# A change to a kernel

A Trainium2 kernel in Tile. Each change is traced through the code before it is run; then its result is given, and at the end why.

## The inputs

From the reference program:

~~~python
kernel_name = 'mk_gnn_ffn_d1_gnn_r8_8d9202'
~~~

The reference program's inputs, by name, type and shape:

~~~text
x: float32 [6250, 256]
src: int32 [206250]
dst: int32 [206250]
L0_gnn_W: float32 [256, 256]
L0_gnn_b: float32 [256]
L0_gnn_prelu_a: float32 [256]
L0_ffn_Wr: float32 [256, 8]
L0_ffn_br: float32 [8]
L0_ffn_W1: float32 [8, 256, 512]
L0_ffn_b1: float32 [8, 512]
L0_ffn_W2: float32 [8, 512, 256]
L0_ffn_b2: float32 [8, 256]
L0_ffn_gamma: float32 [256]
L0_ffn_beta: float32 [256]
~~~

## The kernel

This version passes the check below. Parts that the changes do not touch are left out, as marked.

~~~python
import itertools
import math
from contextlib import ExitStack
import concourse.bass as bass
import concourse.tile as tile
from concourse import mybir
from concourse.bass import ds
from concourse.masks import make_identity
from concourse._compat import with_exitstack
F32 = mybir.dt.float32
BF16 = mybir.dt.bfloat16
F32R = mybir.dt.float32r
F16 = mybir.dt.float16
I32 = mybir.dt.int32
I16 = mybir.dt.int16
AF = mybir.ActivationFunctionType
OP = mybir.AluOpType
AX = mybir.AxisListType
# ... lines 19 to 21 left out
P = 128
FAR = 16383
LN_EPS = 1e-5
# ... lines 25 to 29 left out
def gnn_moe_kernel(
    ctx: ExitStack,
    tc: tile.TileContext,
    x: bass.AP,
    src: bass.AP,
    dst: bass.AP,
    gnn_w: bass.AP,
    gnn_b: bass.AP,
    prelu_a: bass.AP,
    wr: bass.AP,
    br: bass.AP,
    w1: bass.AP,
    b1: bass.AP,
    w2: bass.AP,
    b2: bass.AP,
    gamma: bass.AP,
    beta: bass.AP,
    out: bass.AP,
):
    nc = tc.nc
    N, D = x.shape
    (E,) = src.shape
    NE, _, FF = w1.shape
    NT = -(-N // P)
    ND = D // P
    NF = FF // P
    NCH = -(-E // P)
    NSB = -(-NCH // P)
    NPAD = NT * P
    NC = -(-NPAD // (2 * P))
    NPR = NC * P
    PK = 2 * NT
# ... lines 62 to 74 stand in the diff
    GE = GC * P
    NQ = 14
    NGT = (NT - 4) * QT // (NQ + QT)
    NDT = NT - NGT
    G0 = NDT - 1 - -(-NGT * NQ // QT)
    GM = -(-GC // NQ)
    assert E >= GE and NQ > QT and G0 >= 2
    const = ctx.enter_context(tc.tile_pool(name="const", bufs=1))
    big = ctx.enter_context(tc.tile_pool(name="big", bufs=1))
    main = ExitStack()
    wide = main.enter_context(tc.tile_pool(name="wide", bufs=1))
    ap = main.enter_context(tc.tile_pool(name="ap", bufs=1))
    slots = main.enter_context(tc.tile_pool(name="slots", bufs=1))
    op2 = main.enter_context(tc.tile_pool(name="oh", bufs=2))
    dram = ctx.enter_context(tc.tile_pool(name="dram", bufs=1, space=bass.MemoryType.DRAM))
    def rows_of(i):
        return min(P, N - i * P)
    def node_rows(i):
        r = rows_of(i)
        return [(0, i * P, r)] + ([(r, 0, P - r)] if r < P else [])
    def bcast_row(pool, v, name, eng):
        t = pool.tile([P, v.shape[0]], F32, name=name)
# ... lines 97 to 109 stand in the diff
    bad_i = big.tile([P, 1], I32, name="bad_i")
    mean2 = big.tile([P, NT], F32, name="mean2")
# ... lines 112 to 118 stand in the diff
    g_first = big.tile([P, NGT], F32, name="g_first")
    g_at = big.tile([P, NGT], I32, name="g_at")
    x1_d = dram.tile([NPAD, D], F32, name="x1_d")
    hp2 = [None] * NB_T
    pk_d = dram.tile([NSB * P * P, 2], F32, name="pk_d")
    ident_r = const.tile([P, P], F32R, name="ident_r")
    ident = ident_r.bitcast(F32)
    ident_b = const.tile([P, P], BF16, name="ident_b")
    iota_f = const.tile([P, P], F32, name="iota_f")
    ones = const.tile([P, P], F32, name="ones")
    acc = const.tile([P, D], F32, name="acc")
    back = const.tile([P, NE], F32, name="back")
    iota2 = wide.tile([P, P, 2], BF16, name="iota2")
    keyT = wide.tile([P, NPR], BF16, name="keyT")
    loT = wide.tile([P, NPR], BF16, name="loT")
    early = ap.tile([P, NT * P], F32, name="early", tag="a1")
    room = [0]
    def in_early(words, dtype):
        room[0] += words
        return early[:, room[0] - words : room[0]].bitcast(dtype)
    hk = []
    def h_room(i):
# ... lines 141 to 149 stand in the diff
    with ExitStack() as ph:
        ep = ph.enter_context(tc.tile_pool(name="ep", bufs=1))
        wp = ph.enter_context(tc.tile_pool(name="wp", bufs=1))
        xt_ = ph.enter_context(tc.tile_pool(name="xt_", bufs=2))
        ps_t = ph.enter_context(tc.tile_pool(name="ps_t", bufs=2, space=bass.MemoryType.PSUM))
        ps_h = ph.enter_context(tc.tile_pool(name="ps_h", bufs=2, space=bass.MemoryType.PSUM))
        ps_k = ph.enter_context(tc.tile_pool(name="ps_k", bufs=1, space=bass.MemoryType.PSUM))
        ps_c = ph.enter_context(tc.tile_pool(name="ps_c", bufs=1, space=bass.MemoryType.PSUM))
        fullb = E // (P * P)
        rest = E - fullb * P * P
        rrows, rcols = rest // P, rest % P
        edges = slots.tile([P, 2, NSB, P], I32, name="edges", tag="s1")
        def load_edges(t, v, pad, eng):
# ... lines 163 to 174 left out
            if rcols:
                eng.dma_start(
                    out=t[rrows : rrows + 1, fullb, :rcols],
                    in_=v[E - rcols : E].rearrange("(o e) -> o e", o=1),
                )
            return t
        xbs, x_two = {}, [None]
        def x_load(i):
            if i % 2 == 0:
                x_two[0] = slots.tile([P, 2, TB, D], F32, name="xb", tag=f"s{2 + i // 2}")
            xb = x_two[0][:, i % 2]
            full = min(TB, N // P - i * TB)
            r0 = i * TB * P
            nc.sync.dma_start(
                out=xb[:, :full, :],
                in_=x[r0 : r0 + full * P, :].rearrange("(t p) d -> p t d", p=P),
            )
            for t in range(full, TB):
# ... lines 193 to 203 stand in the diff
        nc.gpsimd.iota(g_i, pattern=[[1, NW], [NW, P]], base=0, channel_multiplier=0)
        g_h = in_early(NG // 2, F16)
        nc.vector.tensor_copy(g_h, g_i)
        mean_m = ep.tile([P, P], F32, name="mean_m")
        nc.vector.memset(mean_m, 1.0 / D)
        ones_b = ep.tile([P, 1], BF16, name="ones_b")
# ... lines 210 to 217 stand in the diff
        nc.gpsimd.memset(acc, 0.0)
        nc.gpsimd.memset(mean2[:, NT - 1 :], 0.0)
        nc.gpsimd.memset(rstd2[:, NT - 1 :], 0.0)
        gi = ep.tile([P, 2 * NGT + 1], I32, name="gi")
# ... lines 222 to 233 stand in the diff
        g_before = ep.tile([P, NGT], F32, name="g_before")
        nc.vector.tensor_scalar(g_before, gi[:, NGT : 2 * NGT], float(NDT), None, op0=OP.is_lt)
        g_part = ep.tile([P, 1], F32, name="g_part")
        nc.vector.tensor_copy(g_part, gi[:, 2 * NGT :])
# ... lines 238 to 254 stand in the diff
        w_c = w_sb
        for k in range(ND):
            nc.vector.tensor_tensor(w_c[:, k, :], w_sb[:, k, :], pw[:, 0], OP.subtract)
        pcnt = ps_c.tile([P, P], F32, name="pcnt")
        s_f = ep.tile([P, NSB], F32, name="s_f")
        cmps = [in_early(NG // 2, BF16) for _ in range(2)]
        nc.vector.tensor_scalar(
            s_f, dst_r[:, :, 0], 0.5, 1.0 / (2 * WP), op0=OP.add, op1=OP.mult
        )
        for b in range(NSB):
            cmp_ = cmps[b % 2]
            nc.vector.tensor_scalar(cmp_, g_h, s_f[:, b : b + 1], None, op0=OP.is_gt)
            for w in range(NW):
                nc.tensor.matmul(
# ... lines 269 to 277 stand in the diff
        pk = slots.tile([P, NSB, P, 2], F32, name="pk", tag="s0")
        hi_i = pk.bitcast(I32)[:, :, :, 1]
        pk_at = pk_d.rearrange("(b p e) f -> p b (e f)", p=P, e=P)
        for b in (slice(0, NSB // 2), slice(NSB // 2, NSB)):
            nc.vector.tensor_scalar(
                hi_i[:, b, :], src_r[:, b, :], 7, None, op0=OP.arith_shift_right
            )
            nc.vector.scalar_tensor_tensor(
                pk[:, b, :, 0], dst_r[:, b, :], float(NT), hi_i[:, b, :], op0=OP.mult, op1=OP.add
            )
            nc.vector.scalar_tensor_tensor(
                pk[:, b, :, 1], hi_i[:, b, :], float(-P), src_r[:, b, :],
                op0=OP.mult, op1=OP.add,
            )
            nc.sync.dma_start(
# ... lines 293 to 299 stand in the diff
        def h_step(m, between):
            if m < NH:
                nt = min(2, NT - 2 * m)
                pt = ps_t.tile([P, 2, ND, P], F32, name="pt")
                for t in range(nt):
                    i, at = divmod(2 * m + t, TB)
                    for k in range(ND):
                        nc.tensor.transpose(
                            pt[:, t, k, :], xbs[i][:, at, k * P : (k + 1) * P], ident
                        )
                xT = xt_.tile([P, 2, ND, P], F32, name="xT")
                nc.scalar.copy(xT[:, :nt], pt[:, :nt])
                turned[m] = nt, xT
            between()
            if m > 0:
                nt, xT = turned.pop(m - 1)
                p = ps_h.tile([P, 2, D], F32, name="p")
                for t in range(nt):
                    for k in range(ND):
                        nc.tensor.matmul(
# ... lines 320 to 326 stand in the diff
                h_step(m, between)
                n -= 1
            return n == 0
        st = ep.tile([P, NT, 6], F32, name="st")
# ... lines 331 to 337 stand in the diff
        wins, runs = {}, {}
        for w in range(NW):
            wins[w] = in_early(WE, I32)
            nc.gpsimd.indirect_dma_start(
# ... lines 342 to 371 stand in the diff
            if u * HG >= NDT * P // 2:
                return
            s = slice(u * HG, (u + 1) * HG)
            pair = []
            at, room_ = 0, unit().bitcast(BF16)
            for v, m in ((loT, P), (keyT, PK)):
                oh = room_[:, at : at + HG * m].rearrange("p (q m t) -> p q m t", m=m, t=2)
                at += HG * m
                nc.vector.tensor_tensor(
                    oh,
                    iota2[:, :m, :].unsqueeze(1).to_broadcast([P, HG // 2, m, 2]),
                    v[:, s].rearrange("p (q t) -> p q t", t=2).unsqueeze(2)
                    .to_broadcast([P, HG // 2, m, 2]),
                    OP.is_equal,
# ... lines 386 to 392 stand in the diff
            s = slice(w * WP, (w + 1) * WP)
            nc.vector.tensor_tensor(
                key, runs[w][:, :, :, 0], q_n[:, s].unsqueeze(2).to_broadcast([P, WP, P]),
                OP.subtract,
            )
        def turn_keys(w):
            key = kts.pop(w)
            s = slice(w * WP, (w + 1) * WP)
            lo = runs[w].rearrange("p j e f -> p j (e f)").bitcast(BF16)
            lo = lo.rearrange("p j (e f) -> p j e f", f=4)
            pks = [ps_k.tile([P, WP, P], BF16, name=f"pk{i}") for i in range(2)]
            for j in range(WP):
                nc.tensor.transpose(pks[0][:, j, :], key[:, j, :], ident_b)
            for j in range(WP):
                nc.tensor.transpose(pks[1][:, j, :], lo[:, j, :, 3], ident_b)
            for v, pk_ in ((keyT, pks[0]), (loT, pks[1])):
                nc.scalar.copy(
# ... lines 410 to 428 stand in the diff
        search(2)
# ... lines 430 to 502 stand in the diff
        br_bc = bcast_row(const, br, "br_bc", nc.sync)
        wr_sb = const.tile([P, ND, NE], F32, name="wr_sb")
        nc.sync.dma_start(out=wr_sb, in_=wr.rearrange("(k p) e -> p k e", p=P))
        np_ = main.enter_context(tc.tile_pool(name="np", bufs=3))
        sp_ = main.enter_context(tc.tile_pool(name="sp", bufs=2))
        gp = main.enter_context(tc.tile_pool(name="gp", bufs=6))
        og = main.enter_context(tc.tile_pool(name="og", bufs=2))
        ps_g = main.enter_context(tc.tile_pool(name="ps_g", bufs=1, space=bass.MemoryType.PSUM))
        ps_a = main.enter_context(tc.tile_pool(name="ps_a", bufs=4, space=bass.MemoryType.PSUM))
        ps_o = main.enter_context(tc.tile_pool(name="ps_o", bufs=3, space=bass.MemoryType.PSUM))
        BG = 4
        NBG = P // 2 // BG
        NHG = P // 2 // HG
        NBH = HG // BG
        tiles, pouts, xs, x1s = {}, {}, {}, {}
        def counts(n, b):
            if n >= NDT:
# ... lines 520 to 523 left out
            for i in range(BG):
                w = n * (P // 2) + b * BG + i
                oh_lo, oh_key = ohs[w // HG]
                q, t = divmod(w % HG, 2)
# ... lines 528 to 531 left out
            nc.scalar.copy(
# ... lines 533 to 535 left out
        def own(n):
            a = tiles[n][:, n, :]
            nc.vector.tensor_tensor(a, a.bitcast(F32), ident, OP.add)
        def sums(n, h0, h1):
            if h0 == 0:
                pouts[n] = ps_o.tile([P, 2, D], F32, name="po")
            for h in range(h0, h1):
                g = (n + 1 + h) % NT
                nc.tensor.matmul(
                    pouts[n].rearrange("p k d -> p (k d)"), tiles[n][:, g, :],
                    hp2[g // TB][:, g % TB].rearrange("p k d -> p (k d)"),
                    start=(h == 0), stop=(h == NT - 1),
                )
        def load(n, name="xs"):
            xs[n] = np_.tile([P, D], F32, name=name, bufs=3 if name == "xs" else 1)
            for p0, r0, r in node_rows(n):
                nc.sync.dma_start(out=xs[n][p0 : p0 + r, :], in_=x[r0 : r0 + r, :])
        def node(n):
# ... lines 554 to 557 left out
            nc.vector.scalar_tensor_tensor(
                x1, x1, dinv[:, n : n + 1], b_bc, op0=OP.mult, op1=OP.add
            )
            low = sp_.tile([P, D], F32, name="low")
            nc.vector.scalar_tensor_tensor(low, x1, 0.0, a_bc, op0=OP.min, op1=OP.mult)
            nc.vector.scalar_tensor_tensor(x1, x1, 0.0, low, op0=OP.max, op1=OP.add)
            nc.vector.tensor_tensor(x1, x1, xs.pop(n), OP.add)
            nc.sync.dma_start(out=x1_d[n * P : (n + 1) * P, :], in_=x1)
        def stat(n):
            x1 = x1s.pop(n)
            st = np_.tile([P, 6], F32, name="st2")
            mv = np_.tile([P, 2], F32, name="mv2")
            nc.vector.bn_stats(st, x1)
            nc.vector.bn_aggr(mv, st)
            r = rows_of(n)
            nc.vector.tensor_copy(mean2[:r, n : n + 1], mv[:r, 0:1])
            rs = rstd2[:, n : n + 1]
            nc.vector.tensor_scalar(rs[:r], mv[:r, 1:2], LN_EPS, None, op0=OP.add)
            nc.scalar.activation(rs[:r], rs[:r], AF.Sqrt)
            nc.vector.reciprocal(rs[:r], rs[:r])
            nc.vector.scalar_tensor_tensor(
                acc[:r], x1[:r], rs[:r], acc[:r], op0=OP.mult, op1=OP.add
            )
        def g_edges(g):
            if g >= NGT:
                return
            for v, t in ((src, g_src), (dst, g_dst)):
                nc.gpsimd.indirect_dma_start(
                    out=t[:, g, :], out_offset=None, in_=v.rearrange("(e o) -> e o", o=1),
                    in_offset=bass.IndirectOffsetOnAxis(ap=g_at[:, g : g + 1], axis=0),
                )
        def g_less(g):
            if g >= NGT:
                return
            nc.vector.scalar_tensor_tensor(
# ... lines 593 to 624 stand in the diff
                if j < NGT * GC:
                    g_rows[j] = gp.tile([P, 2 * D], F32R, name="rows")
                    nc.gpsimd.indirect_dma_start(
                        out=g_rows[j], out_offset=None, in_=hl_d,
                        in_offset=bass.IndirectOffsetOnAxis(
                            ap=g_src[:, j // GC, j % GC : j % GC + 1], axis=0
                        ),
                    )
        def g_chunks(q):
            g, r = divmod(q, NQ)
            return g, range(r * GC // NQ, (r + 1) * GC // NQ) if 0 <= g < NGT else ()
        def g_hot(q):
# ... lines 637 to 640 left out
            for i, c in enumerate(chunks):
                nc.scalar.activation(oh[:, i, :], iota_f, AF.Abs, bias=g_neg[:, g, c : c + 1])
            oh = oh[:, : len(chunks), :]
            nc.scalar.activation(oh, oh.bitcast(F32), AF.Relu, scale=-1.0, bias=1.0)
        def g_sums(q):
# ... lines 646 to 648 left out
            n = NDT + g
            if chunks[0] == 0:
                pouts[n] = ps_g.tile([P, 2, D], F32, name="pg")
                nc.tensor.matmul(
                    pouts[n].rearrange("p k d -> p (k d)"), ident_r,
                    hp2[n // TB][:, n % TB].rearrange("p k d -> p (k d)"),
# ... lines 655 to 657 left out
            for i, c in enumerate(chunks):
                nc.tensor.matmul(
                    pouts[n].rearrange("p k d -> p (k d)"), oh[:, i, :],
                    g_rows.pop(g * GC + c), start=False, stop=(c == GC - 1),
                )
# ... lines 663 to 704 stand in the diff
                q = (n - G0) * NHG + c
                g_hot(q)
                one_hots((n + 1) * NHG + c + 1)
                for b in range(NBH):
                    counts(n + 1, c * NBH + b)
                sums(n, c * NT // NHG, (c + 1) * NT // NHG)
                done, since = divmod(q, NQ)
                done += NDT - 1
                if since == 0 and NDT <= done < NT:
                    node(done)
                if c == 1 and n > 0:
                    node(n - 1)
                    if n + 2 < NDT:
# ... lines 718 to 720 left out
                if since == 2 and NDT <= done < NT:
                    stat(done)
                if since == NQ - QT and NDT - 1 <= done < NT - 1:
                    load(done + 1, "xg")
                if c == 3 and n > 0:
                    stat(n - 1)
                g_sums(q)
                if since == 1 and q > 0:
# ... lines 729 to 739 stand in the diff
            stat(done)
        stat(NDT - 1)
        order.close()
    TN = 4
# ... lines 744 to 746 left out
    late = ctx.enter_context(tc.tile_pool(name="late", bufs=1))
    hp = ctx.enter_context(tc.tile_pool(name="hp", bufs=2))
    xp = ctx.enter_context(tc.tile_pool(name="xp", bufs=AH + 3))
# ... lines 750 to 758 left out
    def take(i):
        yt = xp.tile([P, TN, D], F32, name="yt")
        xt = xp.tile([P, TN, D], F32, name="xt")
        xT = hp.tile([P, ND, TN * P], F32, name="xT2", bufs=AH + 1)
        ahead[i] = yt, xT, xt
        fill(i)
    def fill(i):
        t0, nt = groups[i]
        nc.sync.dma_start(
            out=ahead[i][2][:, :nt, :],
            in_=x1_d[t0 * P : (t0 + nt) * P, :].rearrange("(t p) d -> p t d", p=P),
        )
    def turn(i, ps_x, eng):
        t0, nt = groups[i]
# ... lines 773 to 784 left out
    def biases(i):
        _, nt = groups[i]
# ... lines 787 to 793 left out
    with ExitStack() as ph:
# ... lines 795 to 801 left out
        def route(rp, ps_r, beside, turns):
            junk = rp.tile([P, NT], F32, name="junk")
# ... lines 804 to 845 left out
            first = [col("i0"), col("i1")]
# ... lines 847 to 884 left out
        def otherwise():
            bad = nc.values_load(bad_i[0:1, 0:1], min_val=0, max_val=1)
            with tc.For_i(0, bad), ExitStack() as ph:
                fp = ph.enter_context(tc.tile_pool(name="fp", bufs=1))
                ps_f = ph.enter_context(tc.tile_pool(name="ps_f", bufs=1, space=bass.MemoryType.PSUM))
                NCF = E // P
                left = E - NCF * P
                NTF = N // P
# ... lines 893 to 912 left out
                def degrees(c):
                    d_i = of_chunk(dst, c, FAR, "d_i")
                    h_i = fp.tile([P, 1], I32, name="h_i")
                    nc.vector.tensor_scalar(h_i, d_i, 7, None, op0=OP.arith_shift_right)
                    l_i = fp.tile([P, 1], I32, name="l_i")
                    nc.vector.tensor_scalar(l_i, d_i, P - 1, None, op0=OP.bitwise_and)
                    hl_f = fp.tile([P, 2], F32, name="hl_f")
                    nc.vector.tensor_copy(hl_f[:, 0:1], h_i)
                    nc.vector.tensor_copy(hl_f[:, 1:2], l_i)
                    oh_h = fp.tile([P, NT], F32, name="oh_h")
                    nc.vector.tensor_scalar(oh_h, iota_f[:, :NT], hl_f[:, 0:1], None, op0=OP.is_equal)
                    oh_l = fp.tile([P, P], F32, name="oh_l")
                    nc.vector.tensor_scalar(oh_l, iota_f, hl_f[:, 1:2], None, op0=OP.is_equal)
                    pd = ps_f.tile([P, D], F32, name="pg")[:, :NT]
                    nc.tensor.matmul(pd, oh_l, oh_h, start=True, stop=True)
                    nc.vector.tensor_tensor(deg_f, deg_f, pd, OP.add)
# ... lines 929 to 937 left out
                def layernorm_of(v, mean, rstd):
                    st = fp.tile([P, 6], F32, name="st_o")
# ... lines 940 to 954 left out
                def scaled_h(t):
# ... lines 956 to 960 left out
                    pt = ps_f.tile([P, ND, P], F32, name="pt_o")
# ... lines 962 to 972 left out
                    at = total[:, NTF, :] if t is None else (
# ... lines 974 to 980 left out
                def messages(c):
# ... lines 982 to 984 left out
                    nc.gpsimd.indirect_dma_start(
                        out=g_f, out_offset=None, in_=hs_d,
                        in_offset=bass.IndirectOffsetOnAxis(ap=s_i2, axis=0),
# ... lines 988 to 990 left out
                    with tc.For_i(0, NT) as t:
# ... lines 992 to 996 left out
                        at = total[:, ds(t, 1), :].rearrange("p o d -> p (o d)")
                        nc.vector.tensor_tensor(at, at, pg, OP.add)
                def first_out(t):
                    at = total[:, NTF, :] if t is None else (
# ... lines 1001 to 1007 left out
                    lo = fp.tile([P, D], F32, name="lo_o")
# ... lines 1009 to 1040 left out
        with ExitStack() as once:
            rp = once.enter_context(tc.tile_pool(name="rp", bufs=1))
            ps_r = once.enter_context(
                tc.tile_pool(name="ps_r", bufs=1, space=bass.MemoryType.PSUM)
# ... lines 1045 to 1071 left out
    with ExitStack() as ph:
        op_ = ph.enter_context(tc.tile_pool(name="op", bufs=3))
# ... lines 1074 to 1077 left out
        def layer_1(i):
            t0, nt = groups[i]
# ... lines 1080 to 1093 left out
        def layer_2(i):
            t0, nt = groups[i]
            yt, _, xt = ahead.pop(i)
            hT = hTs.pop(i)
            st = op_.tile([P, TN, 6], F32, name="st3")
            mv = op_.tile([P, TN, 2], F32, name="mv3")
            rs = op_.tile([P, TN], F32, name="rs3")
# ... lines 1101 to 1162 left out
~~~

## The check

Each version is built for the chip and then run in the instruction-level simulator with its race detector on. The run must end, and the outputs must be finite and agree with the reference within bounds. A version can fail by a data race, a semaphore race, a deadlock, NaN or inf, wrong values, a read of memory that it has not written, or a refusal by the build. The simulator fills memory that was never written with NaN and refuses most reads of bytes that still belong to an earlier tile. Tile gives a tile its slot at its first write; tiles of one tag take their slots in the order in which the code first writes them, while other ready work may be reordered; a deadlock over slots is found when the kernel is built.

## Change 1, to the kernel above

~~~diff
--- before.py
+++ after.py
@@ -62,13 +62,15 @@
     TB = 7
     WP = 5
     WE = 512
-    mu = 2.0 * E / N
+    mu = 1.0 * E / N
+    WD = 2 * WP
     spans = [
-        (max(0, int(j * mu - 6 * math.sqrt(j * mu))),
-         min(WE, P + int(j * mu + 6 * math.sqrt(j * mu)))) for j in range(WP)
+        (max(0, int(k * mu - 6 * math.sqrt(k * mu))),
+         min(WE, P + int(k * mu + 6 * math.sqrt(k * mu)))) for k in range(WD)
     ]
-    whole = [(0, WE)] * WP
+    whole = [(0, WE)] * WD
     assert NT % TB == 0 and D == 2 * P and N % 2 == 0 and PK <= P and E >= WE and NC % WP == 0
+    assert N % (2 * NC) == 0
     NB_T = NT // TB
     QT = 4
     GC = 36
@@ -97,13 +99,17 @@
         eng.dma_start(out=t, in_=v.partition_broadcast(P))
         return t
     NW = NC // WP
-    WA = 3
+    WA = 5
     HG = 16
     def unit():
         return op2.tile([P, HG * (P + PK) // 2], F32, name="unit")
-    assert HG * (P + PK) // 2 >= WP * P * 2
+    assert HG * (P + PK) // 2 >= WP * P * 2 <= TB * D and NB_T % 2 == 1
     HK = NT // 2
-    assert NT == 2 * HK + 1
+    RAW = 30
+    SQ = 4
+    SL = -(-(E - 1) // (SQ * P))
+    SLOT = [1, 2, 3, 5, 6, 0, 4]
+    assert NT == 2 * HK + 1 and HK < RAW <= NT and SL < 2 * D
     dinv = big.tile([P, NT], F32, name="dinv")
     rs = big.tile([P, NT], F32, name="rs")
     sc = big.tile([P, NT], F32, name="sc")
@@ -112,7 +118,14 @@
     rstd2 = big.tile([P, NT], F32, name="rstd2")
     hs_d = dram.tile([NPAD, D], F32, name="hs_d")
     hl_d = dram.tile([NPAD, 2 * D], F32, name="hl_d")
-    tot = big.tile([P, 4], F32, name="tot")
+    tot = big.tile([P, SQ + 2], F32, name="tot")
+    lb = big.tile([P, 2 * NC + 1], F32, name="lb")
+    lo_s = big.tile([P, NW, WD], F32, name="lo_s")
+    hi_s = big.tile([P, NW, WD], F32, name="hi_s")
+    st_f = big.tile([P, NW], F32, name="st_f")
+    real = big.tile([P, 1], F32, name="real")
+    so_i = big.tile([P, SQ], I32, name="so_i")
+    deg_d = dram.tile([P, 2 * NC], F32, name="deg_d")
     g_src = big.tile([P, NGT, GC], I32, name="g_src")
     g_dst = big.tile([P, NGT, GC], I32, name="g_dst")
     g_neg = g_dst.bitcast(F32)
@@ -141,9 +154,8 @@
         t = ap.tile([P, NT * P], F32, name="hk", tag=f"a{i}")
         hk.append((i * HK, HK, t[:, : HK * D].rearrange("p (t d) -> p t d", d=D)))
     h_room(0)
-    hk2 = wide.tile([P, 1, D], F32, name="hk2")
     def h_at(n, m=1):
-        i = min(n // HK, 2)
+        i = n // HK
         return hk[i][2][:, n - i * HK : n - i * HK + m, :]
     order = ExitStack()
     order.enter_context(tc.manual_schedule(engines={PE, DVE, ACT, SP, POOL}))
@@ -193,11 +205,13 @@
                 for p0, r0, r in node_rows(i * TB + t):
                     nc.sync.dma_start(out=xb[p0 : p0 + r, t, :], in_=x[r0 : r0 + r, :])
             xbs[i] = xb
+            if i == NB_T - 1:
+                xbs[NB_T] = x_two[0][:, 1].rearrange("p t d -> p (t d)")
         w_sb = ep.tile([P, ND, D], F32, name="w_sb")
         nc.scalar.dma_start(out=w_sb, in_=gnn_w.rearrange("(k p) n -> p k n", p=P))
         dst_r = load_edges(edges[:, 0], dst, FAR, nc.sync)
         src_r = load_edges(edges[:, 1], src, 0, nc.scalar)
-        for i in range(2):
+        for i in range(3):
             x_load(i)
         NG = NW * P
         g_i = in_early(NG, I32)
@@ -210,8 +224,8 @@
         nc.vector.memset(ones_b, 1.0)
         ident_0 = ep.tile([P, P], F32, name="ident_0")
         make_identity(nc, ident_0)
-        q_i = ep.tile([P, NC], I32, name="q_i")
-        nc.gpsimd.iota(q_i, pattern=[[2, NC]], base=0, channel_multiplier=2 * NC)
+        q_i = ep.tile([P, 2 * NC + 1], I32, name="q_i")
+        nc.gpsimd.iota(q_i, pattern=[[1, 2 * NC + 1]], base=0, channel_multiplier=2 * NC)
         iota_i = in_early(2 * P, I32).rearrange("p (i t) -> p i t", t=2)
         nc.gpsimd.iota(iota_i, pattern=[[1, P], [0, 2]], base=0, channel_multiplier=0)
         nc.gpsimd.memset(ones, 1.0)
@@ -222,12 +236,16 @@
         nc.gpsimd.iota(gi[:, :NGT], pattern=[[P, NGT]], base=NDT * P, channel_multiplier=0)
         nc.gpsimd.iota(gi[:, NGT : 2 * NGT], pattern=[[-1, NGT]], base=0, channel_multiplier=1)
         nc.gpsimd.iota(gi[:, 2 * NGT :], pattern=[[0, 1]], base=0, channel_multiplier=GC)
-        q_f = ep.tile([P, NC], F32, name="q_f")
+        q_f = ep.tile([P, 2 * NC + 1], F32, name="q_f")
         nc.vector.tensor_copy(q_f, q_i)
-        q_a = ep.tile([P, NC], F32, name="q_a")
+        q_a = ep.tile([P, 2 * NC + 1], F32, name="q_a")
         nc.vector.tensor_scalar(q_a, q_f, -1.0, 0.5, op0=OP.mult, op1=OP.add)
         q_n = ep.tile([P, NC], F32, name="q_n")
-        nc.vector.tensor_scalar(q_n, q_f, float(NT), None, op0=OP.mult)
+        nc.vector.tensor_scalar(
+            q_n, q_f[:, : 2 * NC].rearrange("p (c t) -> p c t", t=2)[:, :, 0], float(NT), None,
+            op0=OP.mult,
+        )
+        nc.vector.tensor_scalar(real, q_f[:, 0:1], float(N), None, op0=OP.is_lt)
         nc.vector.tensor_copy(ident_r, ident_0)
         nc.vector.tensor_copy(ident_b, ident_0)
         nc.vector.tensor_copy(g_first, gi[:, :NGT])
@@ -238,17 +256,13 @@
         nc.vector.tensor_copy(iota_f, iota_i[:, :, 0])
         nc.vector.tensor_copy(iota2, iota_i)
         nc.vector.tensor_scalar(back, iota_f[:, :NE], float(NE), None, op0=OP.subtract)
-        base = ep.tile([P, NW, WP], F32, name="base")
-        for j in range(WP):
-            for wa, wz, (e0, e1) in ((0, NW - 1, spans[j]), (NW - 1, NW, whole[j])):
-                nc.gpsimd.memset(
-                    base[:, wa:wz, j], e0 + (e1 - e0) / 2.0 if j < WA else float(e0)
-                )
-        none = ep.tile([P, NC], F32, name="none")
-        nc.vector.tensor_scalar(none, q_f, float(N), float(WE), op0=OP.is_ge, op1=OP.mult)
-        nc.vector.tensor_tensor(
-            base, base, none.rearrange("p (w j) -> p w j", j=WP), OP.add
-        )
+        base = ep.tile([P, NW, WD], F32, name="base")
+        for k, (e0, e1) in enumerate(spans):
+            nc.gpsimd.memset(
+                base[:, : NW - 1, k], e0 + (e1 - e0) / 2.0 if k < WA else float(e0)
+            )
+        nc.gpsimd.memset(base[:, NW - 1, :WA], WE / 2.0)
+        nc.gpsimd.memset(base[:, NW - 1, WA:], 0.0)
         pw = ps_h.tile([P, 2, D], F32, name="p")
         for k in range(ND):
             nc.tensor.matmul(pw[:, 0], mean_m, w_sb[:, k, :], start=(k == 0), stop=(k == ND - 1))
@@ -269,9 +283,8 @@
                     pcnt[:, w : w + 1], cmp_[:, w * P : (w + 1) * P], ones_b,
                     start=(b == 0 and w == 0), stop=(b == NSB - 1), skip_group_check=True,
                 )
-        st_f = ep.tile([P, NW], F32, name="st_f")
         st_i = ep.tile([P, NW], I32, name="st_i")
-        st_a = ep.tile([P, NW, WP], F32, name="st_a")
+        st_a = ep.tile([P, NW, WD], F32, name="st_a")
         nc.vector.tensor_scalar(st_f, pcnt[:, :NW], 1.0, 0.0, op0=OP.subtract, op1=OP.max)
         nc.vector.tensor_scalar(st_f, st_f, float(P), float(E - WE), op0=OP.mult, op1=OP.min)
         nc.vector.tensor_copy(st_i, st_f)
@@ -293,7 +306,7 @@
                 out=pk_at[:, b, :], in_=pk[:, b].rearrange("p b e f -> p b (e f)")
             )
         nc.vector.tensor_tensor(
-            st_a, st_f.unsqueeze(2).to_broadcast([P, NW, WP]), base, OP.add
+            st_a, st_f.unsqueeze(2).to_broadcast([P, NW, WD]), base, OP.add
         )
         turned = {}
         NH = -(-NT // 2)
@@ -320,7 +333,12 @@
                             p[:, t], xT[:, t, k, :], w_c[:, k, :],
                             start=(k == 0), stop=(k == ND - 1),
                         )
-                nc.scalar.copy(h_at(2 * (m - 1), nt), p[:, :nt])
+                n = 2 * (m - 1)
+                if n < RAW:
+                    nc.scalar.copy(h_at(n, nt), p[:, :nt])
+                else:
+                    for t in range(nt):
+                        parts(n + t, p[:, t])
         steps = iter(range(NH + 1))
         def h_some(n, between=lambda: None):
             for m in itertools.islice(steps, n):
@@ -331,7 +349,7 @@
         def x_stats(i):
             for t in range(TB):
                 nc.vector.bn_stats(st[:, i * TB + t, :], xbs[i][:, t, :])
-        r_f = ep.tile([P, NC], F32, name="r_f")
+        r_f = ep.tile([P, 2 * NC + 1], F32, name="r_f")
         r_i = ep.tile([P, NC], I32, name="r_i")
         junk = in_early(WE // 2, BF16)
         junk_a = in_early(WE // 2, BF16)
@@ -342,30 +360,47 @@
                 out=wins[w], out_offset=None, in_=dst.rearrange("(e o) -> e o", o=1),
                 in_offset=bass.IndirectOffsetOnAxis(ap=st_i[:, w : w + 1], axis=0),
             )
+        for k, (e0, e1) in enumerate(spans):
+            nc.gpsimd.memset(lo_s[:, : NW - 1, k], float(e0) if e0 > 0 else -1.0)
+            nc.gpsimd.memset(hi_s[:, : NW - 1, k], float(e1))
+        nc.gpsimd.memset(lo_s[:, NW - 1, :], -1.0)
+        nc.gpsimd.memset(hi_s[:, NW - 1, :], float(WE))
+        nc.gpsimd.memset(tot, 0.0)
+        nc.gpsimd.iota(so_i, pattern=[[SL, SQ]], base=0, channel_multiplier=SQ * SL)
+        def below(w, c, e0, e1):
+            nc.vector.tensor_scalar(
+                junk[:, e0:e1], wins[w][:, e0:e1], q_f[:, c : c + 1], 0.0,
+                op0=OP.is_lt, op1=OP.add, accum_out=r_f[:, c : c + 1],
+            )
         def search(w):
-            c0 = w * WP
-            for j, (e0, e1) in enumerate(spans if w < NW - 1 else whole):
-                c = c0 + j
-                if j < WA:
+            c0 = w * WD
+            for k, (e0, e1) in enumerate(spans if w < NW - 1 else whole):
+                c = c0 + k
+                if k < WA:
                     nc.scalar.activation(
                         junk_a[:, e0:e1], wins[w][:, e0:e1], AF.Sign, bias=q_a[:, c : c + 1],
                         accum_out=r_f[:, c : c + 1],
                     )
                 else:
-                    nc.vector.tensor_scalar(
-                        junk[:, e0:e1], wins[w][:, e0:e1], q_f[:, c : c + 1], 0.0,
-                        op0=OP.is_lt, op1=OP.add, accum_out=r_f[:, c : c + 1],
-                    )
-            for j0, j1, by in ((WA, WP, 1.0), (0, WA, -0.5)):
+                    below(w, c, e0, e1)
+            if w == NW - 1:
+                below(w, c0 + WD, 0, WE)
+            for k0, k1, by in ((WA, WD, 1.0), (0, WA, -0.5)):
                 nc.vector.scalar_tensor_tensor(
-                    r_i[:, c0 + j0 : c0 + j1], r_f[:, c0 + j0 : c0 + j1], by, st_a[:, w, j0:j1],
+                    lb[:, c0 + k0 : c0 + k1], r_f[:, c0 + k0 : c0 + k1], by, st_a[:, w, k0:k1],
                     op0=OP.mult, op1=OP.add,
                 )
-            runs[w] = unit()[:, : WP * P * 2].rearrange("p (j e f) -> p j e f", j=WP, f=2)
-            for j in itertools.chain(range(WA, WP), range(WA)):
+            nc.vector.tensor_copy(
+                r_i[:, w * WP : (w + 1) * WP],
+                lb[:, c0 : c0 + WD].rearrange("p (j t) -> p j t", t=2)[:, :, 0],
+            )
+            at = xbs[NB_T - 1 + 1] if w == 2 else unit()
+            runs[w] = at[:, : WP * P * 2].rearrange("p (j e f) -> p j e f", j=WP, f=2)
+            for j in range(WP):
+                c = w * WP + j
                 nc.gpsimd.indirect_dma_start(
                     out=runs[w][:, j].rearrange("p e f -> p (e f)"), out_offset=None, in_=pk_d,
-                    in_offset=bass.IndirectOffsetOnAxis(ap=r_i[:, c0 + j : c0 + j + 1], axis=0),
+                    in_offset=bass.IndirectOffsetOnAxis(ap=r_i[:, c : c + 1], axis=0),
                 )
         ohs = {}
         def one_hots(u):
@@ -386,7 +421,6 @@
                 )
                 pair.append(oh)
             ohs[u] = pair
-        ev = slots.tile([P, NPR, 2], BF16, name="ev", tag=f"s{NB_T - 1}")
         kts = {}
         def keys(w):
             key = kts[w] = wp.tile([P, WP, P], BF16, name="key")
@@ -410,19 +444,62 @@
                     v.rearrange("s (p c) -> s p c", c=NC)[:, :, s],
                     pk_.rearrange("s c p -> s p c"),
                 )
-        def key_hots(w):
-            s = slice(w * WP, (w + 1) * WP)
-            k = keyT.rearrange("s (p c) -> s p c", c=NC)[:, :, s]
-            e = ev.rearrange("s (p c) j -> s p c j", c=NC)[:, :, s, :]
-            nc.vector.tensor_scalar(e[:, :, :, 0], k, float(NT), None, op0=OP.is_lt)
+        for i in range(3, NB_T):
+            x_load(i)
+        dm = ep.tile([P, NT], F32, name="dm")
+        va = ep.tile([P, NT], F32, name="va")
+        def x_rstd():
+            nc.vector.tensor_tensor(dm, st[:, :, 1], st[:, :, 4], OP.subtract)
+            nc.vector.tensor_tensor(va, st[:, :, 2], st[:, :, 5], OP.add)
+            nc.vector.scalar_tensor_tensor(dm, dm, 0.25, dm, op0=OP.mult, op1=OP.mult)
+            nc.vector.scalar_tensor_tensor(va, va, 1.0 / D, dm, op0=OP.mult, op1=OP.add)
+            nc.vector.tensor_scalar(va, va, LN_EPS, None, op0=OP.add)
+            nc.scalar.activation(rs, va, AF.Sqrt)
+            nc.vector.reciprocal(rs, rs)
+        deg = ep.tile([P, 2 * NC], F32, name="deg")
+        deg_r = ep.tile([NT, P], F32, name="deg_r")
+        def degrees():
+            nc.vector.tensor_tensor(deg, lb[:, 1:], lb[:, : 2 * NC], OP.subtract)
+            nc.vector.tensor_scalar(deg, deg, 0.0, real, op0=OP.max, op1=OP.mult)
+            nc.sync.dma_start(out=deg_d, in_=deg)
+            nc.sync.dma_start(
+                out=deg_r,
+                in_=deg_d.rearrange("p k -> (p k)")[:NPAD].rearrange("(t i) -> t i", i=P),
+            )
+        def scales():
+            pdeg = pcnt[:, NW : NW + NT]
+            nc.tensor.transpose(pdeg, deg_r, ident[:NT, :NT])
+            nc.scalar.activation(dinv, pdeg, AF.Sqrt, bias=1.0)
+            nc.vector.reciprocal(dinv, dinv)
+            nc.vector.tensor_tensor(sc, rs, dinv, OP.mult)
+        left = [min(TB, NT - i * TB) for i in range(NB_T)]
+        def parts(n, h):
+            i, t = divmod(n, TB)
+            if hp2[i] is None:
+                hp2[i] = slots.tile([P, TB, 2, D], F32R, name=f"hp{i}", tag=f"s{SLOT[i]}")
+            s = sc[:, n : n + 1]
+            hi, lo = (hp2[i][:, t, k, :] for k in range(2))
+            nc.scalar.activation(hi, h, AF.Copy, scale=s)
             nc.vector.scalar_tensor_tensor(
-                e[:, :, :, 1], k, float(2 * NT), e[:, :, :, 0], op0=OP.is_lt, op1=OP.subtract
-            )
-        for i in range(2, NB_T):
-            x_load(i)
+                lo, h, s, hi.bitcast(F32), op0=OP.mult, op1=OP.subtract
+            )
+            left[i] -= 1
+            if left[i] == 0:
+                nc.sync.dma_start(
+                    out=hl_d[i * TB * P : (i + 1) * TB * P, :]
+                    .rearrange("(t p) d -> p t d", p=P),
+                    in_=hp2[i].rearrange("p t k d -> p t (k d)").bitcast(F32),
+                )
+        kept = iter(range(RAW))
+        def kept_parts(k):
+            for n in itertools.islice(kept, k):
+                parts(n, h_at(n)[:, 0, :])
+        def turned_keys(w):
+            keys(w)
+            turn_keys(w)
         h_some(2)
         search(0)
-        h_some(2)
+        h_some(1)
         search(1)
         x_stats(0)
         h_some(2)
@@ -430,73 +507,55 @@
         x_stats(1)
         h_some(2)
         search(3)
+        x_stats(2)
+        h_some(2)
+        search(4)
+        degrees()
+        h_room(1)
+        x_stats(3)
+        turned_keys(0)
+        h_some(2)
+        x_stats(4)
+        turned_keys(1)
+        h_some(2)
+        x_stats(5)
         h_some(1)
-        search(4)
-        x_stats(2)
-        h_room(1)
-        hk.append((2 * HK, 1, hk2))
-        h_some(2)
-        dm = ep.tile([P, NT], F32, name="dm")
-        va = ep.tile([P, NT], F32, name="va")
-        for w in range(NW):
-            keys(w)
-            turn_keys(w)
-            if w + 3 < NB_T:
-                x_stats(w + 3)
-            if w + 4 == NB_T:
-                nc.vector.tensor_tensor(dm, st[:, :, 1], st[:, :, 4], OP.subtract)
-                nc.vector.tensor_tensor(va, st[:, :, 2], st[:, :, 5], OP.add)
-                nc.vector.scalar_tensor_tensor(dm, dm, 0.25, dm, op0=OP.mult, op1=OP.mult)
-                nc.vector.scalar_tensor_tensor(va, va, 1.0 / D, dm, op0=OP.mult, op1=OP.add)
-                nc.vector.tensor_scalar(va, va, LN_EPS, None, op0=OP.add)
-                nc.scalar.activation(rs, va, AF.Sqrt)
-            if w + 1 == NW:
-                nc.vector.reciprocal(rs, rs)
-            h_some(2 if w + 1 < NW else 1)
-            key_hots(w)
-        pdeg = pcnt[:, NW : NW + NT]
-        for n in range(NT):
-            nc.tensor.matmul(
-                pdeg[:, n : n + 1],
-                ev[:, n * P // 2 : (n + 1) * P // 2, :].rearrange("s i j -> s (i j)"), ones_b,
-                start=True, stop=True, skip_group_check=True,
-            )
-        deg = ep.tile([P, NT], F32, name="deg")
-        nc.vector.tensor_scalar(deg, pdeg, 1.0, None, op0=OP.add)
-        nc.scalar.activation(dinv, deg, AF.Sqrt)
-        nc.vector.reciprocal(dinv, dinv)
-        nc.vector.tensor_tensor(sc, rs, dinv, OP.mult)
-        def parts(n):
-            i, t = divmod(n, TB)
-            if t == 0:
-                hp2[i] = slots.tile([P, TB, 2, D], F32R, name=f"hp{i}", tag=f"s{i}")
-            h = h_at(n)[:, 0, :]
-            s = sc[:, n : n + 1]
-            hi, lo = (hp2[i][:, t, k, :] for k in range(2))
-            nc.scalar.activation(hi, h, AF.Copy, scale=s)
-            nc.vector.scalar_tensor_tensor(
-                lo, h, s, hi.bitcast(F32), op0=OP.mult, op1=OP.subtract
-            )
-        ns = iter(range(NT))
-        def some_parts(k):
-            for n in itertools.islice(ns, k):
-                parts(n)
-        made = 0
-        while h_some(1, lambda: some_parts(3)):
+        turned_keys(2)
+        x_stats(6)
+        h_some(1)
+        x_rstd()
+        h_some(1)
+        scales()
+        made = RAW // 2
+        while h_some(1, lambda: kept_parts(2)):
             made += 1
-            if made in (3, 5):
-                one_hots(made // 4)
+            if made == RAW // 2 + 2:
+                turned_keys(3)
+            if made == RAW // 2 + 4:
+                turned_keys(4)
+            if made in (RAW // 2 + 5, RAW // 2 + 7):
+                one_hots((made - RAW // 2 - 5) // 2)
+        kept_parts(21 - 2 * (NH + 1 - RAW // 2 - 1))
+        in_tile = ep.tile([NT, 1], F32, name="in_tile")
+        nc.vector.tensor_reduce(in_tile, deg_r, AX.X, OP.add)
+        many = ep.tile([NT, 2], F32, name="many")
+        nc.vector.tensor_scalar(
+            many[:, 0:1], g_before[:NT, 0:1], -1.0, 1.0, op0=OP.mult, op1=OP.add
+        )
+        nc.vector.scalar_tensor_tensor(
+            tot[:NT, SQ + 1 : SQ + 2], in_tile, float(GE), many[:, 0:1],
+            op0=OP.is_gt, op1=OP.mult,
+        )
+        g_sum = ep.tile([NT, NGT], F32, name="g_sum")
+        nc.vector.tensor_scalar(g_sum, g_before[:NT], in_tile, None, op0=OP.mult)
         pto = ps_h.tile([P, 2, D], F32, name="p")
-        nc.tensor.matmul(pto[:NT, 0, :P], deg, ones, start=True, stop=True)
-        tto = ep.tile([P, P], F32, name="tto")
-        nc.scalar.copy(tto[:NT], pto[:NT, 0, :P])
-        nc.tensor.matmul(pto[:, 1, :NGT], tto[:NT], g_before[:NT], start=True, stop=True)
+        nc.tensor.matmul(pto[:, 0, :NGT], ones[:NT], g_sum, start=True, stop=True)
         g_s = ep.tile([P, NGT], F32, name="g_s")
-        nc.vector.tensor_tensor(g_s, pto[:, 1, :NGT], g_first, OP.subtract)
-        nc.vector.tensor_scalar(g_s, g_s, 0.0, float(E - GE), op0=OP.max, op1=OP.min)
+        nc.vector.tensor_scalar(
+            g_s, pto[:, 0, :NGT], 0.0, float(E - GE), op0=OP.max, op1=OP.min
+        )
         nc.vector.tensor_scalar(g_at, g_s, g_part, None, op0=OP.add)
-        nc.vector.tensor_reduce(tot[:, 3:4], deg[:, NDT:], AX.X, OP.add)
-        nc.vector.tensor_reduce(tot[:, 0:1], deg, AX.X, OP.add)
+        nc.vector.tensor_scalar(so_i, so_i, float(E - 1 - SL), None, op0=OP.min)
     with main:
         b_bc = bcast_row(wide, gnn_b, "b_bc", nc.sync)
         a_bc = bcast_row(wide, prelu_a, "a_bc", nc.sync)
@@ -593,32 +652,60 @@
                 g_neg[:, g, :], g_dst[:, g, :], -1.0,
                 g_first[:, g : g + 1].to_broadcast([P, GC]), op0=OP.mult, op1=OP.add,
             )
+        sorts = []
+        def g_sorts():
+            for q in range(SQ):
+                t = gp.tile([P, 2 * D], I32, name="piece", tag="rows")
+                nc.gpsimd.indirect_dma_start(
+                    out=t[:, : SL + 1], out_offset=None, in_=dst.rearrange("(e o) -> e o", o=1),
+                    in_offset=bass.IndirectOffsetOnAxis(ap=so_i[:, q : q + 1], axis=0),
+                )
+                sorts.append(t)
+        def g_sorted(q):
+            t = sorts[q]
+            some = sp_.tile([P, D], F32, name="low").bitcast(BF16)[:, :SL]
+            nc.vector.scalar_tensor_tensor(
+                some, t[:, :SL], 0.0, t[:, 1 : SL + 1], op0=OP.add, op1=OP.is_gt,
+                accum_out=tot[:, q : q + 1],
+            )
         def g_check():
-            least = np_.tile([P, 1], F32, name="least", bufs=1)
-            nc.vector.tensor_reduce(least, keyT, AX.X, OP.min)
-            nc.vector.tensor_scalar(tot[:, 1:2], least, 0.0, None, op0=OP.is_lt)
-            some = sp_.tile([P, D], F32, name="low").bitcast(BF16)[:, : NGT * GC]
-            flat = g_neg.rearrange("p g c -> p (g c)")
-            nc.vector.tensor_scalar(some, flat, 0.5, None, op0=OP.is_lt)
-            nc.vector.scalar_tensor_tensor(
-                some, flat, 0.5 - P, some, op0=OP.is_gt, op1=OP.mult
-            )
-            nc.vector.tensor_reduce(tot[:, 2:3], some, AX.X, OP.add)
-            nc.vector.tensor_tensor(tot[:, 2:3], tot[:, 3:4], tot[:, 2:3], OP.subtract)
-            pt = ps_o.tile([P, 2, D], F32, name="po")[:, 0, :3]
-            nc.tensor.matmul(pt, ones, tot[:, :3], start=True, stop=True)
-            bad_f = np_.tile([P, 3], F32, name="bad_f", bufs=1)
+            K = 2 * NC
+            some = sp_.tile([P, D], F32, name="low")
+            rel, bad = some[:, : K + 1], some[:, K + 1 : 2 * K + 2 + NC]
+            first = np_.tile([P, D], F32, name="xs")[:, : K + 1]
+            nc.vector.tensor_scalar(first, lb, float(E), None, op0=OP.is_lt)
+            nc.vector.tensor_tensor(
+                rel[:, :K].rearrange("p (w k) -> p w k", k=WD),
+                lb[:, :K].rearrange("p (w k) -> p w k", k=WD),
+                st_f.unsqueeze(2).to_broadcast([P, NW, WD]), OP.subtract,
+            )
+            nc.vector.tensor_tensor(rel[:, K:], lb[:, K:], st_f[:, NW - 1 :], OP.subtract)
+            nc.vector.tensor_tensor(
+                bad[:, :K], rel[:, :K], hi_s.rearrange("p w k -> p (w k)"), OP.is_ge
+            )
+            nc.vector.tensor_scalar(bad[:, K : K + 1], rel[:, K:], float(WE), None, op0=OP.is_ge)
+            nc.vector.tensor_tensor(bad[:, : K + 1], bad[:, : K + 1], first, OP.mult)
+            nc.vector.tensor_tensor(
+                rel[:, :K], rel[:, :K], lo_s.rearrange("p w k -> p (w k)"), OP.is_le
+            )
+            nc.vector.tensor_tensor(bad[:, :K], bad[:, :K], rel[:, :K], OP.add)
+            a, z = (
+                lb[:, t : t + K].rearrange("p (c t) -> p c t", t=2)[:, :, k]
+                for t, k in ((0, 0), (1, 1))
+            )
+            nc.vector.tensor_tensor(bad[:, K + 1 :], z, a, OP.subtract)
             nc.vector.tensor_scalar(
-                bad_f[:, 0:1], pt[:, 0:1], float(E + NPAD), None, op0=OP.not_equal
-            )
-            nc.vector.scalar_tensor_tensor(
-                bad_f[:, 0:1], pt[:, 1:2], 0.5, bad_f[:, 0:1], op0=OP.is_gt, op1=OP.max
-            )
-            nc.vector.scalar_tensor_tensor(
-                bad_f[:, 0:1], pt[:, 2:3], float(NGT * P), bad_f[:, 0:1],
-                op0=OP.not_equal, op1=OP.max,
-            )
-            nc.vector.tensor_copy(bad_i, bad_f[:, 0:1])
+                bad[:, K + 1 :], bad[:, K + 1 :], float(P), None, op0=OP.is_gt
+            )
+            nc.vector.tensor_reduce(tot[:, SQ : SQ + 1], bad, AX.X, OP.add)
+            nc.vector.tensor_tensor(
+                tot[:, SQ : SQ + 1], tot[:, SQ : SQ + 1], real, OP.mult
+            )
+            pt = ps_o.tile([P, 2, D], F32, name="po")[:, 0, : SQ + 2]
+            nc.tensor.matmul(pt, ones, tot, start=True, stop=True)
+            bad_f = np_.tile([P, 1], F32, name="bad_f", bufs=1)
+            nc.vector.tensor_reduce(bad_f, pt, AX.X, OP.add)
+            nc.vector.tensor_scalar(bad_i, bad_f, 0.5, None, op0=OP.is_gt)
         g_rows, g_hots, g_put = {}, {}, itertools.count()
         def fetch(n):
             for j in itertools.islice(g_put, n):
@@ -663,42 +750,34 @@
             fetch(len(chunks))
         for n in range(3):
             load(n)
-        def keep(i):
-            nc.sync.dma_start(
-                out=hl_d[i * TB * P : (i + 1) * TB * P, :].rearrange("(t p) d -> p t d", p=P),
-                in_=hp2[i].rearrange("p t k d -> p t (k d)").bitcast(F32),
-            )
+        g_sorts()
+        for g in range(3):
+            g_edges(g)
         def counts_of(n, c):
             for b in range(NBH):
                 counts(n, c * NBH + b)
-        kept, summed = 0, 0
-        for n in ns:
-            parts(n)
-            if n % TB == TB - 1 or n == HK + 2:
-                for kept in range(kept, (n + 1) // TB):
-                    keep(kept)
-                kept = (n + 1) // TB
-            if n == HK + 2:
-                counts_of(0, 0)
-                counts_of(0, 1)
-                one_hots(2)
-            if n == HK + 5:
-                counts_of(0, 2)
-                one_hots(3)
-            if n == HK + 7:
-                counts_of(0, 3)
-            if n > HK + 7:
-                sums(0, summed, n)
-                summed = n
+        kept_parts(HK - 21)
+        counts_of(0, 0)
+        one_hots(2)
+        counts_of(0, 1)
+        one_hots(3)
+        kept_parts(2)
+        counts_of(0, 2)
+        kept_parts(2)
+        counts_of(0, 3)
+        kept_parts(RAW)
         own(0)
         one_hots(NHG)
         one_hots(NHG + 1)
-        sums(0, summed, NT)
-        for c in range(NHG):
+        sums(0, 0, NT // 2)
+        counts_of(1, 0)
+        one_hots(NHG + 2)
+        counts_of(1, 1)
+        one_hots(NHG + 3)
+        sums(0, NT // 2, NT)
+        for c in range(2, NHG):
             counts_of(1, c)
             one_hots(NHG + 2 + c) if c < 3 else None
-        for g in range(3):
-            g_edges(g)
         assert NHG == QT
         for n in range(1, NDT):
             for c in range(NHG):
@@ -729,11 +808,13 @@
                     g_edges(q // NQ + 3)
                 if since == 9 and q > 0:
                     g_less(q // NQ + 3)
+                if n == 1:
+                    g_sorted(c)
             if n == max(G0 - 2, 1):
                 for g in range(3):
                     g_less(g)
                 fetch(6)
-            if n == NDT - 3:
+            if n == max(G0 - 2, 1) + 2:
                 g_check()
         node(NDT - 1)
         if since < 2:
~~~

### Trace

1. Hunks in order.
   - Constants: `mu` halves, `WD = 2 * WP = 10`, new `spans`, `whole` and an assert.
   - `WA = 5`, `RAW = 30`, `SQ`, `SL`, `SLOT`.
   - `tot` in `big` widens to [P,6]; new `big` tiles: `lb` [P,2*NC+1], `lo_s`, `hi_s`, `st_f`, `real`, `so_i`; DRAM `deg_d`.
   - `hk2` is dropped and `h_at` altered.
   - `x_load` adds `xbs[NB_T]`; three loads come early.
   - `q_i`, `q_f`, `q_a` widen to 2*NC+1. `base` and `st_a` widen to WD.
   - `h_step` sends tiles from 30 on straight from PSUM to `parts`.
   - `search` fills `lb` and `r_i`; run 2 goes to the spare half of the last x tile.
   - `ev` and `key_hots` are removed. `x_rstd`, `degrees`, `scales`, and `parts` with `SLOT` tags are new.
   - The schedule of searches, keys and h steps is redrawn. `g_s` comes from `in_tile`.
   - `g_sorts` and `g_sorted` are new, `g_check` is rewritten, and the main loop prologue is reordered.

2. Sizes. `SLOT` has 7 entries, so NB_T = 7, NT = 49 and HK = 24. NPAD = 6272, NC = ceil(6272/256) = 25, NW = 5, and 2*NC+1 = 51. N lies in 6145..6272 with N % 50 == 0, so N is 6150, 6200 or 6250. RAW = 30 lies between 24 and 49. The asserts on these numbers hold.

3. Does `h_room(1)` precede the first h tile in `hk[1]`? Steps m by code: 0-1, 2, 3-4, an elided or context `h_some(2)` 5-6, 7-8, then `h_room(1)`, 9-10, 11-12, 13, 14, 15. A copy at step m stores n = 2(m-1). Tile 24 comes at m = 13, after `h_room(1)`. The last plain copy is m = 15, tiles 28 and 29. Tile 30 comes at m = 16, after `scales()`, so `sc` exists for `parts`. If the context count shifts by one, m = 13 still follows the room.

4. How many kept parts precede the last x transposes? The while loop runs m = 16..25, ten trips of 2, making 20. Then `21 - 2 * (26 - 15 - 1)` = 1, so tiles 0..20 are made. Tile 21 opens `hp3` on tag s5, which is x block 6 plus run 2. Its transposes (m = 21..24) and `turned_keys(2)` are all earlier. `hp0` takes s1 (edges, read earlier), `hp1` s2 at tile 7, `hp2` s3 at tile 14, `hp4` s6 with no earlier holder, `hp5` s0 at tile 35 (pk, stored long before), and `hp6` s4 at tile 42 (m = 22; x tiles 28..41 are transposed by m = 20). No slot cycle appears.

5. Run buffers: runs 0, 1, 3, 4 use `unit()` with 2 bufs. The gather for run 3 waits for `turned_keys(0)`, which needs run 0, DVE, PE and ACT only. The Pool gathers for `wins` and the memsets come earlier in the code, so `search(4)` on DVE and ACT does not depend on the waiting Pool gather. Run 2 lands in `x_two[0][:, 1]`, 1792 words for 1280, set by `x_load(6)`, which the loop `range(3, NB_T)` calls before `search(2)`.

6. PSUM in `parts(n + t, p[:, t])`: ACT reads the bank, then DVE reads `h` from it with `hi` from SBUF, one PSUM input. The Trainium skill's PSUM page says read against read on one bank also collides across engines, but Tile orders same-bank accesses of two engines within a tensor. That closes it.

7. Who writes each column of `lb` [P,51]? It has no memset; Pool clears only `tot`, `lo_s`, `hi_s` and others. The sole writer is in `search`: `lb[:, c0 + k0 : c0 + k1], r_f[:, c0 + k0 : c0 + k1], by, st_a[:, w, k0:k1]` with (k0,k1) = (5,10) and (0,5), and `c0 = w * WD`.
   - w = 0: columns 5..9 and 0..4.
   - w = 2: columns 25..29 and 20..24.
   - w = 4: c0 = 40, columns 45..49 and 40..44.
   
   Together they cover 0..49. Is column 50 covered by the extra branch? `if w == NW - 1: below(w, c0 + WD, 0, WE)` has c = 50, but `below` writes `accum_out=r_f[:, c : c + 1]`, so only `r_f[:, 50]` gets a value. No line turns `r_f[:, 50]` plus the window start into `lb[:, 50]`. `st_a[:, 4, :]` has only 10 columns, and no printed line reads `r_f[:, 50]` at all. `lb` is a new name, so unchanged left-out lines are not expected to write it.

8. Who reads column 50? `degrees()`, called right after `search(4)`: `nc.vector.tensor_tensor(deg, lb[:, 1:], lb[:, : 2 * NC], OP.subtract)`. `lb[:, 1:]` is columns 1..50, so `deg[:, 49]` on all 128 partitions takes never-written bytes. They would be NaN in the simulator. The value then goes through `op0=OP.max` and `real` into `deg_d`, `deg_r`, `dinv` and `sc`. Later `g_check` reads the same column in `first` and `rel[:, K:]`. No earlier tile's write can stand in for it, as `big` has one buffer and its own tag for `lb`. The damage is the last node of every partition's 50.

9. Remaining places, briefly. `deg_d` is 128*50 = 6400 words, and the first 6272 read as [49,128] fit. `scales` transposes [49,128] into `pcnt[:, 5:54]` with `ident[:NT, :NT]`; the shapes agree. `bias=1.0` for Sqrt is an immediate already used with Relu. In `g_check`, `some` is [P,256]: 51 for `rel`, then columns 51..126 for `bad`, 76 wide: 50, 1 and 25, all written before the reduce. `tot` rows past NT in column 5 hold the memset 0. `g_sum` uses K = 49 rows against `ones[:NT]`. `sorts` holds four of six `rows` buffers, read at n = 1 by `g_sorted`; `fetch(6)` comes afterwards in the code.

10. Weighing. The slot order, the PSUM sharing and the shapes close. The missing write of `lb[:, 50]` does not depend on any schedule, and its first reader is `degrees()`, ahead of any output. NaN or wrong degrees would only follow from that read. The forecast is a read of memory never written.

Verdict before the run: it reads memory that it has not written, or goes out of bounds (chance of passing: 4 in 100).

### Result

The version deadlocked.

~~~text
DeadlockException: Deadlock detected!
Tile xs_2080 (needed by I-2081, InstTensorScalarPtr from kernel.py::676) is waiting for a slot of tag 'xs' (without tag= or offset=, a tile's tag is its name) of pool 'np' (bufs=3); all of that tag's slots are held by xs_1519, xs_1732, xs_1933.
Tile rows_2145 (needed by I-2148, InstDMACopy from kernel.py::714) is waiting for a slot of tag 'rows' (without tag= or offset=, a tile's tag is its name) of pool 'gp' (bufs=6); all of that tag's slots are held by rows_1946, rows_2002, rows_2006, rows_2067, rows_2071, rows_2075.
If the tiles on a line above must be live at the same time, raise bufs= for their tag or give some of them another tag.
  line 1240, in kernel: with _tile.TileContext(nc) as tc:
~~~

## Trying a fix

`xs_2080` is `first` in `g_check`, taken from tag 'xs'. With NDT = 39 and G0 = 3 the check is called at the end of n = 3. By then `load(n + 2)` at n = 1, 2, 3 has filled the three slots (`xs_1519`, `xs_1732`, `xs_1933`) for nodes 3, 4, 5. Only `node(3)`, behind the check on DVE, frees one. The line `first = np_.tile([P, D], F32, name="xs")` sets this off. `rows_2145` follows: its six holders are the rows still unsummed after n = 3, and their sums stall behind DVE. `first` needs 51 words without a load slot; `some` has 129 unused, so no pool grows. Separately, step 7's unwritten `lb[:, 50]` remains: the window start must be added to `r_f[:, 50]`.

~~~diff
--- before.py
+++ after.py
@@ -386,4 +386,7 @@
             if w == NW - 1:
                 below(w, c0 + WD, 0, WE)
+                nc.vector.tensor_tensor(
+                    lb[:, c0 + WD :], r_f[:, c0 + WD :], st_f[:, w : w + 1], OP.add
+                )
             for k0, k1, by in ((WA, WD, 1.0), (0, WA, -0.5)):
                 nc.vector.scalar_tensor_tensor(
@@ -673,5 +676,5 @@
             some = sp_.tile([P, D], F32, name="low")
             rel, bad = some[:, : K + 1], some[:, K + 1 : 2 * K + 2 + NC]
-            first = np_.tile([P, D], F32, name="xs")[:, : K + 1]
+            first = some[:, 2 * K + 2 + NC : 3 * K + 3 + NC]
             nc.vector.tensor_scalar(first, lb, float(E), None, op0=OP.is_lt)
             nc.vector.tensor_tensor(
~~~

`first` now occupies columns 127 to 177 of `some`, past `bad`, so `g_check` asks for no load slot and DVE reaches `node(3)`; the rows then drain. Column 50 of `lb` gets count plus window start before `degrees()` reads it. No tile is added, so space totals stand. The build stopped before anything ran, so a race or wrong value elsewhere in this large change may still show; that is the main weight against passing. Chance of passing: 77 in 100.

The patched version passed the check.

The run confirms that the whole patch cures the fault for the check; it was not run on a chip. No run tested either hunk alone, so the write of `lb[:, 50]` is not separately proven. "Only `node(3)`" is too narrow: `node(4)` and `node(5)` free the other two slots, also behind the check. The quoted `load(n + 2)` stands in left-out lines, so it is likely. Nothing of the change is given up.

## Why change 1 failed

The rule is in the message: a tile waits for a slot of its tag. That the wait never ends follows from the code's order, since DVE is under `tc.manual_schedule` and the next read that frees an `xs` slot comes after the first write of `first`. Before the change, the check's own tiles in that pool, `least` and `bad_f`, had names of their own with bufs=1 and took no `xs` slot.

The second fault has its own rule, from the check's description: memory that was never written holds NaN, and a version can fail by a read of it. A count in `r_f` writes nothing in `lb`, so each column that `degrees()` reads needs a writer of its own. The removed code had no boundary column: it made the degrees from `keyT` through `ev`.

On a chip. The build stops while the instructions are being ordered, so no program exists and nothing reaches a chip.

The trace in hindsight. Step 9 is where the fault was missed, though the widths it gives are right. It checked the widths of `some`, `rel` and `bad` but never asked which pool `first` draws from. Step 4 counted slots only for the `slots` tags, yet step 10 says "The slot order, the PSUM sharing and the shapes close." The part on the slot order is false. Listing the live `xs` tiles at the call of `g_check` would have shown the fault.

Steps 7 and 8 found a second fault, which the failed build hid: it stopped before any simulation, so that read was never run. The patched version supplies the missing write. Step 10 ranked only what the trace had found.

Step 3's "an elided or context" step was needless: each `h_some` call is printed, and its count is right.

To carry over. When a helper borrows a rotating tag by name, count that tag's live tiles at the helper's call site. If they fill the slots, the last use of at least one of them must not wait, directly or through another engine, for the borrowed tile's first write. On one engine under a manual schedule, that use must come earlier in the code.
